# A change to a kernel

A Trainium2 kernel in Tile for eight cores. Each change is traced through the code before it is run; then its result is given, and at the end why.

## The inputs

From the reference program:

~~~python
kernel_name = 'mk_seq_postln_d1_jaxref_r8_bfee4a'
_drawn_inputs = setup_float32
def setup_float32(seed: int=0):
    np.random.seed(seed)
    _w = jnp.asarray
    def _L0_attn_setup():
        import jax, jax.numpy as jnp
        import numpy as np
        B, L, D, H = (2, 256, 128, 16)
        C = D // H
        SCALE = 1.0 / np.sqrt(D).astype(np.float32)
        key = jax.random.key(0)
        ks = jax.random.split(key, 5)
        return {'x': jax.random.normal(ks[0], (B, L, D), dtype=jnp.float32), 'w_qkv': jax.random.normal(ks[1], (3 * D, D), dtype=jnp.float32) * (1.0 / np.sqrt(D)), 'b_qkv': jax.random.normal(ks[2], (3 * D,), dtype=jnp.float32) * 0.02, 'w_o': jax.random.normal(ks[3], (D, D), dtype=jnp.float32) * (1.0 / np.sqrt(D)), 'b_o': jax.random.normal(ks[4], (D,), dtype=jnp.float32) * 0.02}
    _L0_attn_in = _L0_attn_setup()
    def _L0_ffn_setup():
        import jax, jax.numpy as jnp
        import numpy as np
        NUM_EXPERTS = 8
        N_EMBD = 128
        D_FF = 4 * N_EMBD
        B, S = (4, 256)
        key = jax.random.key(0)
        ks = jax.random.split(key, 6)
        x = jax.random.normal(ks[0], (B, S, N_EMBD), dtype=jnp.float32)
        gate_w = jax.random.normal(ks[1], (N_EMBD, NUM_EXPERTS), dtype=jnp.float32) * 0.02
        w1 = jax.random.normal(ks[2], (NUM_EXPERTS, N_EMBD, D_FF), dtype=jnp.float32) * 0.02
        b1 = jnp.zeros((NUM_EXPERTS, D_FF), dtype=jnp.float32)
        w2 = jax.random.normal(ks[3], (NUM_EXPERTS, D_FF, N_EMBD), dtype=jnp.float32) * 0.02
        b2 = jnp.zeros((NUM_EXPERTS, N_EMBD), dtype=jnp.float32)
        return {'x': x, 'gate_w': gate_w, 'w1': w1, 'b1': b1, 'w2': w2, 'b2': b2}
    _L0_ffn_in = _L0_ffn_setup()
    _d = {'L0_attn_x': _L0_attn_in['x'], 'L0_attn_w_qkv': _L0_attn_in['w_qkv'], 'L0_attn_b_qkv': _L0_attn_in['b_qkv'], 'L0_attn_w_o': _L0_attn_in['w_o'], 'L0_attn_b_o': _L0_attn_in['b_o'], 'L0_ffn_gate_w': _L0_ffn_in['gate_w'], 'L0_ffn_w1': _L0_ffn_in['w1'], 'L0_ffn_b1': _L0_ffn_in['b1'], 'L0_ffn_w2': _L0_ffn_in['w2'], 'L0_ffn_b2': _L0_ffn_in['b2']}
    _x0 = _d['L0_attn_x']
    _d['L0_attn_x'] = jax.random.normal(jax.random.fold_in(jax.random.key(0), 1), (8, 512, 128), dtype=_x0.dtype)
    del _x0
    return _d
def setup_float32(seed=0):
    import zlib
    import numpy as np
    out = dict(_drawn_inputs(seed))
    spreads = {'L0_ffn_b1': (0.0, 0.8), 'L0_ffn_b2': (0.0, 0.477)}
    factors = {'L0_attn_b_qkv': 4.89,
     'L0_attn_b_o': 5.421,
     'L0_ffn_gate_w': 3.068,
     'L0_ffn_w1': 6.179,
     'L0_ffn_w2': 5.617}
    for name, (base, spread) in spreads.items():
        noise = np.random.default_rng([zlib.crc32(name.encode()), seed]).standard_normal(out[name].shape)
        drawn = base * np.exp(spread * noise) if base else spread * noise
        out[name] = jnp.asarray(drawn.astype(out[name].dtype))
    for name, factor in factors.items():
        out[name] = (out[name] * factor).astype(out[name].dtype)
    return out
def setup_inputs():
    return {k: jnp.asarray(v).astype(jnp.bfloat16) for k, v in setup_float32(0).items()}
~~~

## The kernel

This version passes the check below.

~~~python
import numpy as np
import concourse.bass as bass
import concourse.tile as tile
from concourse import mybir
from concourse.libnrt import get_dma_mask_from_physical, PhysicalAddress, ArmIdentity
BF = mybir.dt.bfloat16
F16 = mybir.dt.float16
F32 = mybir.dt.float32
I32 = mybir.dt.int32
U32 = mybir.dt.uint32
AF = mybir.ActivationFunctionType
OP = mybir.AluOpType
AX = mybir.AxisListType
ET = mybir.EngineType
SCALE = float(1.0 / np.sqrt(128.0))
EPS = 1e-5
CAP = 96
NS = 3
CAPB = 64
SAFE = 36.0
def input_shard_spec():
    return {"L0_attn_x": (("core_a", "core_b", "hbm"), None, None)}
def phys_of(arm, logical):
    for k in range(128):
        a = ArmIdentity(arm.node_id_4 * 128 + k, n=512 if arm.node_id_4 else 128)
        if a.logical == logical:
            return k
    raise AssertionError
def kernel(tc, ins, outs):
    nc = tc.nc
    out = outs[0]
    x = ins["L0_attn_x"]
    wqkv, bqkv = ins["L0_attn_w_qkv"], ins["L0_attn_b_qkv"]
    wo, bo = ins["L0_attn_w_o"], ins["L0_attn_b_o"]
    gw, w1, b1, w2, b2 = (ins["L0_ffn_" + k] for k in ("gate_w", "w1", "b1", "w2", "b2"))
    ar = np.arange(128)
    cf = np.zeros((128, 3 * 128 + 4 + 8 + 8 + 8 + 4), np.float32)
    cf[:, 0:128] = np.eye(128)
    cf[:, 128:256] = ar[:, None] < ar[None, :]
    cf[:, 256:384] = (ar[:, None] // 8) == (ar[None, :] // 8)
    for i in range(4):
        cf[:, 384 + i] = ((ar // 8) % 4 == i)
    for e in range(8):
        cf[:, 388 + e] = ar + CAP * e
        cf[0, 396 + e] = CAP * e
        cf[0, 404 + e] = CAPB * e
    for b in range(4):
        cf[:, 412 + b] = ar + 128 * b
    cf_d = nc.inline_tensor(cf, name="constf")
    from contextlib import ExitStack
    with ExitStack() as st:
        P1 = st.enter_context(tc.tile_pool(name="p1", bufs=1))
        PW = st.enter_context(tc.tile_pool(name="pw", bufs=3))
        PP = st.enter_context(tc.tile_pool(name="pp", bufs=8))
        psS = st.enter_context(tc.tile_pool(name="psS", bufs=2, space=bass.MemoryType.PSUM))
        psN = st.enter_context(tc.tile_pool(name="psN", bufs=2, space=bass.MemoryType.PSUM))
        psM = st.enter_context(tc.tile_pool(name="psM", bufs=2, space=bass.MemoryType.PSUM))
        nc.scalar.preload_act_table_set("natural_log_exp_and_others")
        def T(shape, dt, name):
            return P1.tile(shape, dt, name=name)
        x_sb = T([128, 4, 128], BF, "x_sb")
        nc.sync.dma_start(out=x_sb[:], in_=x[0].rearrange("(p t) d -> p t d", p=128))
        wq_sb = T([128, 3, 128], BF, "wq_sb")
        nc.scalar.dma_start(out=wq_sb[:], in_=wqkv[:, :].rearrange("(t p) d -> p t d", p=128))
        bq_sb = T([128, 3], BF, "bq_sb")
        nc.sync.dma_start(out=bq_sb[:], in_=bqkv[:].rearrange("(t p) -> p t", p=128))
        cst = T([128, 416], F32, "cst")
        nc.sync.dma_start(out=cst[:], in_=cf_d[:, :])
        wo_sb = T([128, 128], BF, "wo_sb")
        nc.sync.dma_start(out=wo_sb[:], in_=wo[:, :])
        gw_sb = T([128, 8], BF, "gw_sb")
        nc.sync.dma_start(out=gw_sb[:], in_=gw[:, :])
        w1_sb = T([128, 8, 512], BF, "w1_sb")
        w10 = T([128, 8, 512], BF, "w10")
        nc.sync.dma_start(out=w1_sb[:], in_=w1[:, :, :].rearrange("e p f -> p e f"))
        nc.sync.dma_start(out=w10[:], in_=w1[:, 0:1, :].rearrange("e o f -> o e f").broadcast_to([128, 8, 512]))
        bo_sb = T([128, 1], BF, "bo_sb")
        nc.sync.dma_start(out=bo_sb[:], in_=bo[:].rearrange("(e o) -> e o", o=1))
        w1p = T([128, 8, 512], BF, "w1p")
        w2_sb = T([128, 8, 4, 128], BF, "w2_sb")
        b2_sb = T([8, 128], BF, "b2_sb")
        b2r = T([1, 8, 128], BF, "b2r")
        iof = T([128, 128], F32, "iof")
        idb = T([128, 128], BF, "idb")
        z32 = T([128, 512], BF, "z32")
        onz = T([128, 4, 32], BF, "onz")
        vz = T([128, 4, 4, 128], BF, "vz")
        mhalf = T([128, 2], F32, "mhalf")
        ebase = T([128, 8], F32, "ebase")
        onesb = T([128, 128], BF, "onesb")
        ones16 = T([128, 128], F16, "ones16")
        onr = T([128, 128], BF, "onr")
        iota8 = T([128, 8], U32, "iota8")
        iosl = T([128, 8 * CAP], F16, "iosl")
        sid = T([128, 8, 128], F16, "sid")
        sidB = T([128, 4, 128], F16, "sidB")
        posB = T([128, 128], F16, "posB")
        land = T([128, 8, 4, 128], BF, "land")
        bqf = T([128, 3], F32, "bqf")
        def transp(dst, srcs, copy, pool=None, tag="m"):
            ps = (pool or psM).tile([128, 512], BF, name="ps_t", tag=tag)
            for n, s in enumerate(srcs):
                nc.tensor.transpose(ps[:, n * 128:(n + 1) * 128], s, idb[:])
            copy(dst, ps[:, 0:128 * len(srcs)])
        x1b = T([128, 5, 128], BF, "x1b")
        xT = T([128, 512], BF, "xT")
        wT = T([128, 384], BF, "wT")
        qT = T([128, 512], BF, "qT")
        kT = T([128, 512], BF, "kT")
        kTm = T([128, 4, 512], BF, "kTm")
        def proj(k):
            ps = psM.tile([128, 512], F32, name="ps_q", tag="m")
            nc.tensor.matmul(ps[:], lhsT=wT[:, k * 128:(k + 1) * 128], rhs=xT[:], start=True, stop=True)
            return ps
        with tc.manual_schedule(engines={ET.Activation, ET.PE, ET.DVE, ET.Pool}):
            nc.gpsimd.iota(iof[:], pattern=[[1, 128]], base=0, channel_multiplier=-1, allow_small_or_imprecise_dtypes=True)
            nc.vector.memset(z32[:], 0.0)
            nc.vector.tensor_scalar(idb[:], iof[:], 0.0, None, op0=OP.is_equal)
            warm = psS.tile([128, 2, 512], F32, name="S")
            for k in range(8):
                nc.tensor.matmul(warm[:, k % 2, :], lhsT=z32[:, 0:128], rhs=z32[:], start=True, stop=True)
            nc.gpsimd.memset(vz[:].rearrange("p a b c -> p (a b c)").bitcast(U32), 0)
            nc.gpsimd.tensor_copy(bqf[:], bq_sb[:])
            nc.vector.memset(onz[:], 0.0)
            for i in range(4):
                nc.vector.memset(onz[:, i, 8 * i:8 * i + 8], 1.0)
            nc.vector.memset(mhalf[:], -0.5)
            nc.vector.memset(ebase[:], float(np.e))
            nc.vector.memset(onesb[:], 1.0)
            nc.vector.memset(ones16[:], 1.0)
            nc.vector.memset(x1b[:, :, 0:1], 1.0)
            nc.vector.memset(onr[:], 0.0)
            nc.vector.memset(onr[0:1, :], 1.0)
            nc.vector.memset(onr[32:33, :], 1.0)
            transp(xT[:], [x_sb[:, t, :] for t in range(4)], nc.vector.tensor_copy, psN, "nd")
            transp(wT[:, 128:256], [wq_sb[:, 1, :]], nc.scalar.copy)
            transp(wT[:, 0:128], [wq_sb[:, 0, :]], nc.scalar.copy, psN, "nd")
            psk = proj(1)
            psq = proj(0)
            nc.vector.tensor_scalar(kTm[:, 0, :], psk[:], bqf[:, 1:2], cst[:, 384:385], op0=OP.add, op1=OP.mult)
            nc.scalar.activation(qT[:], psq[:], AF.Identity, bias=bqf[:, 0:1])
            nc.scalar.activation(kT[:], psk[:], AF.Identity, bias=bqf[:, 1:2])
            transp(wT[:, 256:384], [wq_sb[:, 2, :]], nc.vector.tensor_copy)
        nc.sync.dma_start(out=w2_sb[:], in_=w2[:, :, :].rearrange("e (c p) d -> p e c d", p=128))
        nc.sync.dma_start(out=b2_sb[:], in_=b2[:, :])
        nc.sync.dma_start(out=b2r[:], in_=b2[:, :].rearrange("(o e) d -> o e d", o=1))
        def keep_warm(nd, n, first=False):
            for k in range(n):
                nc.tensor.matmul(nd[:, 256:512], lhsT=z32[:, 0:128], rhs=z32[:, 0:256], start=first, stop=first,
                                 skip_group_check=True)
        def v_proj():
            psv = psM.tile([128, 512], F32, name="ps_v", tag="m")
            for mc in range(4):
                sl = slice(mc * 128, (mc + 1) * 128)
                nc.tensor.matmul(psv[:, sl], lhsT=xT[:, sl], rhs=wT[:, 256:384], start=True, stop=True)
            for i in range(4):
                src = psv[:].rearrange("p (m j c) -> p m j c", m=4, j=4)[:, :, :, 8 * i:8 * i + 8]
                dst = vz[:, i].rearrange("p m (j c) -> p m j c", j=4)[:, :, :, 8 * i:8 * i + 8]
                nc.vector.tensor_copy(dst, src)
                if i < 3:
                    nc.vector.tensor_scalar(kTm[:, i + 1, :], kT[:], cst[:, 385 + i:386 + i], None, op0=OP.mult)
        WG = T([128, 136], BF, "WG")
        WGl = T([128, 8], BF, "WGl")
        XG = T([128, 136], BF, "XG")
        brow = T([128, 136], BF, "brow")
        csn = T([128, 8], F32, "csn")
        trib = T([128, 128], BF, "trib")
        blkb = T([128, 128], BF, "blkb")
        id16 = T([128, 128], F16, "id16")
        baser = T([128, 2, 8], BF, "baser")
        flag = T([128, 1], I32, "flag")
        fb = T([128, 1], F32, "fb")
        sq = T([128, 2, 512], BF, "sq")
        mm = T([128, 2], F32, "mm")
        bd = T([128, 1], F32, "bd")
        def pool_w1(es):
            for e in es:
                nc.gpsimd.tensor_tensor(w1p[:, e, :], w1_sb[:, e, :], w10[:, e, :], op=OP.subtract)
        def pool_a():
            nc.gpsimd.memset(brow[:], 0.0)
            nc.gpsimd.tensor_scalar(XG[:, 0:128], cst[:, 0:128], 2.0, None, op0=OP.mult)
            nc.gpsimd.tensor_scalar(XG[:, 128:136], gw_sb[:], 2.0, None, op0=OP.mult)
            nc.gpsimd.iota(iota8[:], pattern=[[1, 8]], base=0, channel_multiplier=0, allow_small_or_imprecise_dtypes=True)
            nc.gpsimd.iota(iosl[:], pattern=[[1, 8 * CAP]], base=0, channel_multiplier=0, allow_small_or_imprecise_dtypes=True)
            nc.gpsimd.iota(sid[:], pattern=[[CAP, 8], [0, 128]], base=0, channel_multiplier=1, allow_small_or_imprecise_dtypes=True)
            nc.gpsimd.iota(sidB[:], pattern=[[128, 4], [0, 128]], base=0, channel_multiplier=1, allow_small_or_imprecise_dtypes=True)
            nc.gpsimd.tensor_copy(trib[:], cst[:, 128:256])
            nc.gpsimd.tensor_copy(baser[:].rearrange("p a b -> p (a b)"), cst[:, 396:412])
            nc.gpsimd.tensor_copy(id16[:], cst[:, 0:128])
            nc.gpsimd.tensor_copy(blkb[:], cst[:, 256:384])
            nc.gpsimd.tensor_tensor(sq[:, 0, :], qT[:], qT[:], op=OP.mult)
            nc.gpsimd.tensor_tensor(sq[:, 1, :], kT[:], kT[:], op=OP.mult)
            pool_w1(range(6))
        def pool_b():
            pool_w1(range(6, 8))
            nc.sync.dma_start(out=w1p[0:1], in_=b1[:, :].rearrange("(o e) f -> o e f", o=1))
        def pool_c():
            nc.gpsimd.memset(land[:].rearrange("p a b c -> p (a b c)").bitcast(U32), 0)
        def derived_a():
            transp(WG[:, 0:128], [wo_sb[:]], nc.vector.tensor_copy)
            psg = psM.tile([128, 16], F32, name="ps_wg", tag="m")
            nc.tensor.matmul(psg[:, 0:8], lhsT=wo_sb[:], rhs=gw_sb[:], start=True, stop=True)
            nc.tensor.matmul(psg[:, 8:16], lhsT=onesb[:], rhs=gw_sb[:], start=True, stop=True)
            nc.vector.tensor_copy(WG[:, 128:136], psg[:, 0:8])
            nc.vector.tensor_tensor(WGl[:], psg[:, 0:8], WG[:, 128:136], op=OP.subtract)
            nc.vector.tensor_scalar(csn[:], psg[:, 8:16], -1.0, None, op0=OP.mult)
        def derived_b():
            psb = psM.tile([1, 136], F32, name="ps_br", tag="m")
            kw = dict(skip_group_check=True)
            nc.tensor.matmul(psb[:, 0:128], lhsT=bo_sb[:], rhs=idb[:], start=True, stop=False, **kw)
            nc.tensor.matmul(psb[:, 128:136], lhsT=bo_sb[:], rhs=gw_sb[:], start=False, stop=False, **kw)
            nc.tensor.matmul(psb[:, 128:136], lhsT=bq_sb[:, 2:3], rhs=WGl[:], start=False, stop=False, **kw)
            nc.tensor.matmul(psb[:], lhsT=bq_sb[:, 2:3], rhs=WG[:], start=False, stop=True, **kw)
            nc.vector.tensor_copy(brow[0:1, :], psb[:])
            nc.vector.tensor_tensor(brow[32:33, :], psb[:], brow[0:1, :], op=OP.subtract)
        def guard(n):
            ps = psM.tile([128, 512], F32, name="ps_bd", tag="m")
            nc.tensor.matmul(ps[:], lhsT=blkb[:], rhs=sq[:, n, :], start=True, stop=True)
            nc.vector.tensor_reduce(mm[:, n:n + 1], ps[:], axis=AX.X, op=OP.max)
            if n == 1:
                nc.vector.tensor_tensor(bd[:], mm[:, 0:1], mm[:, 1:2], op=OP.mult)
        def guard_diag():
            db = T([128, 128], BF, "db")
            nc.vector.tensor_scalar(db[:], idb[:], bd[:], None, op0=OP.mult)
            return db
        def guard_flag(db):
            ps2 = psM.tile([128, 128], F32, name="ps_bd2", tag="m")
            nc.tensor.matmul(ps2[:], lhsT=onesb[:], rhs=db[:], start=True, stop=True)
            bm = T([128, 1], F32, "bm")
            nc.vector.tensor_reduce(bm[:], ps2[:], axis=AX.X, op=OP.max)
            nc.vector.tensor_scalar(fb[:], bm[:], (SAFE / SCALE) ** 2, None, op0=OP.is_gt)
        headsT = T([128, 512], BF, "headsT")
        x1 = T([128, 5, 128], F32, "x1")
        pw_ = T([128, 5], F32, "pw_")
        oh = T([128, 5, 8], BF, "oh")
        yo = T([128, 4, 128], BF, "yo")
        perm = T([128, NS, 8 * CAP], BF, "perm")
        posT = T([128, NS * 128], F16, "posT")
        permB = T([128, 512], BF, "permB")
        permTB = T([128, 4, 128], BF, "permTB")
        xsB = T([128, 512], BF, "xsB")
        ysB = T([128, 4, 128], BF, "ysB")
        def qk(u):
            c, i, jp = u // 8, (u // 2) % 4, u % 2
            S = psS.tile([128, 2, 512], F32, name="S")
            for mc in range(4):
                for hh in range(2):
                    r = slice(32 * (2 * jp + hh), 32 * (2 * jp + hh) + 32)
                    nc.tensor.matmul(S[:, hh, mc * 128:(mc + 1) * 128], lhsT=kTm[r, i, mc * 128:(mc + 1) * 128],
                                     rhs=qT[r, c * 128:(c + 1) * 128], start=True, stop=True,
                                     tile_position=(32 * (2 * jp + hh), 0))
            pt = PP.tile([128, 2, 512], BF, name="pt")
            nc.scalar.activation(pt[:], S[:], AF.Exp, scale=SCALE)
            return pt
        def av(nd, i, pts):
            kw = dict(skip_group_check=True)
            for mc in range(4):
                for dn in range(2):
                    for j in range(4):
                        r = slice(32 * j, 32 * j + 32)
                        nc.tensor.matmul(nd[r, dn * 128:(dn + 1) * 128],
                                         lhsT=onz[:, i, :] if dn else vz[:, i, mc, r],
                                         rhs=pts[j // 2][:, j % 2, mc * 128:(mc + 1) * 128],
                                         start=(i == 0 and mc == 0 and dn == 0), stop=(i == 3 and mc == 3),
                                         tile_position=(0, 32 * j), **kw)
        def norm_rc(nd):
            rc = PW.tile([128, 128], F32, name="rc")
            nc.vector.reciprocal(rc[:], nd[:, 128:256])
            return rc
        def norm_mul(t, nd, rc):
            nc.vector.tensor_tensor(headsT[:, t * 128:(t + 1) * 128], nd[:, 0:128], rc[:], op=OP.mult)
        def z_mm(t, xt=None, ht=None, pool=None, tag="m"):
            sl = slice(t * 128, (t + 1) * 128)
            xt = xT[:, sl] if xt is None else xt
            ht = headsT[:, sl] if ht is None else ht
            pz = (pool or psM).tile([128, 136], F32, name="ps_z", tag=tag)
            kw = dict(skip_group_check=True)
            nc.tensor.matmul(pz[:], lhsT=xt, rhs=XG[:], start=True, stop=False, **kw)
            nc.tensor.matmul(pz[:], lhsT=onr[:], rhs=brow[:], start=False, stop=False, **kw)
            nc.tensor.matmul(pz[:, 128:136], lhsT=ht, rhs=WGl[:], start=False, stop=False, **kw)
            nc.tensor.matmul(pz[:], lhsT=ht, rhs=WG[:], start=False, stop=True, **kw)
            return pz
        def ln_stats(src, mv=None, rs=None):
            bs = PW.tile([128, 6], F32, name="bs")
            nc.vector.bn_stats(bs[:], src)
            mv = PW.tile([128, 2], F32, name="mv") if mv is None else mv
            nc.vector.bn_aggr(mv[:], bs[:])
            ve = PW.tile([128, 1], F32, name="ve")
            nc.vector.tensor_scalar(ve[:], mv[:, 1:2], EPS, None, op0=OP.add)
            rs = PW.tile([128, 1], F32, name="rs") if rs is None else rs
            nc.gpsimd.tensor_tensor(rs[:], ve[:], mhalf[:, 0:1], op=OP.pow)
            return mv, rs
        def onehot(t, pz, mv):
            L = PW.tile([128, 8], F32, name="L")
            nc.vector.scalar_tensor_tensor(L[:], csn[:], mv[:, 0:1], pz[:, 128:136], op0=OP.mult, op1=OP.add)
            mx = PW.tile([128, 8], F32, name="mx")
            nc.vector.max(mx[:], L[:])
            ix = PW.tile([128, 8], U32, name="ix")
            nc.vector.max_index(ix[:], mx[:], L[:])
            nc.vector.tensor_tensor(oh[:, t, :], iota8[:], ix[:, 0:1].broadcast_to([128, 8]), op=OP.is_equal)
            return L, mx
        def x1_out(t, pz, mv, rs, which):
            dst, lo = (x1b, 1) if which == 0 else (x1, 0)
            nc.vector.tensor_scalar(dst[:, t, lo:128], pz[:, lo:128], mv[:, 0:1], rs[:], op0=OP.subtract, op1=OP.mult)
        def prob_pow(L, mx, rs):
            Ls = PW.tile([128, 8], F32, name="Ls")
            nc.vector.tensor_scalar(Ls[:], L[:], mx[:, 0:1], rs[:], op0=OP.subtract, op1=OP.mult)
            ex = PW.tile([128, 8], F32, name="ex")
            nc.gpsimd.tensor_tensor(ex[:], ebase[:], Ls[:], op=OP.pow)
            return ex
        def prob_sum(t, ex):
            sm = PW.tile([128, 1], F32, name="sm")
            nc.vector.reduce_sum(sm[:], ex[:], axis=AX.X)
            nc.vector.reciprocal(pw_[:, t:t + 1], sm[:])
        def post_dve(t, pz):
            mv, rs = ln_stats(pz[:, 0:128])
            L, mx = onehot(t, pz, mv)
            x1_out(t, pz, mv, rs, 0)
            x1_out(t, pz, mv, rs, 1)
            return prob_pow(L, mx, rs)
        def rank_mm(t):
            pk = psM.tile([128, 8], F32, name="ps_k", tag="m")
            nc.tensor.matmul(pk[:], lhsT=onr[:], rhs=baser[:, t // NS, :], start=True, stop=False)
            for tt in range(t % NS):
                nc.tensor.matmul(pk[:], lhsT=onesb[:], rhs=oh[:, tt, :], start=False, stop=False)
            nc.tensor.matmul(pk[:], lhsT=trib[:], rhs=oh[:, t, :], start=False, stop=True)
            return pk
        def rank_dve(t, pk):
            jk = PW.tile([128, 8], F32, name="jk")
            pos = PW.tile([128, 1], F32, name="pos")
            nc.vector.scalar_tensor_tensor(jk[:], pk[:], 1.0, oh[:, t, :], op0=OP.mult, op1=OP.mult, accum_out=pos[:])
            if t < NS:
                nc.vector.tensor_scalar(perm[:, t, :], iosl[:], pos[:], None, op0=OP.is_equal)
            else:
                nc.vector.tensor_scalar(permB[:], iosl[:, 0:512], pos[:], None, op0=OP.is_equal)
            dp = PW.tile([128, 128], F16, name="dp")
            nc.vector.tensor_scalar(dp[:], id16[:], pos[:], None, op0=OP.mult)
            return dp
        def pos_mm(dp):
            pp = psM.tile([128, 128], F32, name="ps_p", tag="m")
            nc.tensor.matmul(pp[:], lhsT=ones16[:], rhs=dp[:], start=True, stop=True)
            return pp
        def pos_bc(t, pp):
            sl = slice(t * 128, (t + 1) * 128)
            nc.vector.tensor_copy(posT[:, sl], pp[:])
        def build_permT(t):
            sl = slice(128 * t, 128 * t + 128)
            pb = posT[0:CAP, sl].rearrange("p (o n) -> p o n", o=1).broadcast_to([CAP, 8, 128])
            nc.vector.tensor_tensor(permT[0:CAP, :, sl], pb, sid[0:CAP], op=OP.is_equal)
        xs = T([128, 8 * CAP], BF, "xs")
        permT = T([128, 8, NS * 128], BF, "permT")
        H = 4 * CAP
        def gather_mm(h):
            ps = psM.tile([128, H], F32, name="ps_g", tag="m")
            for t in range(NS):
                nc.tensor.matmul(ps[:], lhsT=x1b[:, t, :], rhs=perm[:, t, h * H:(h + 1) * H],
                                 start=(t == 0), stop=(t == NS - 1))
            return ps
        def gather_ev(h, ps):
            nc.scalar.copy(xs[:, h * H:(h + 1) * H], ps[:])
        def count_mm(ts):
            ps = psM.tile([128, 8], F32, name="ps_c", tag="m")
            for t in ts:
                nc.tensor.matmul(ps[:], lhsT=onesb[:], rhs=oh[:, t, :], start=(t == ts[0]), stop=(t == ts[-1]))
            return ps
        fb2 = T([128, 1], F32, "fb2")
        def overflow(ps, cap, prev, dst):
            cm = PW.tile([128, 1], F32, name="cm")
            nc.vector.tensor_reduce(cm[:], ps[:], axis=AX.X, op=OP.max)
            nc.vector.tensor_scalar(dst[:], cm[:], float(cap), prev[:], op0=OP.is_gt, op1=OP.max)
        def gather_b():
            ps = psM.tile([128, 512], F32, name="ps_g", tag="m")
            nc.tensor.matmul(ps[:], lhsT=x1b[:, 3, :], rhs=permB[:], start=True, stop=True)
            for k in range(2):
                sl = slice(256 * k, 256 * k + 256)
                nc.vector.tensor_copy(xsB[:, sl], ps[:, sl])
        def permT_b(dp):
            pp = psM.tile([128, 128], F32, name="ps_p", tag="m")
            nc.tensor.matmul(pp[:], lhsT=ones16[:], rhs=dp[:], start=True, stop=True)
            nc.vector.tensor_copy(posB[:], pp[:])
            pb = posB[:].rearrange("p (o n) -> p o n", o=1).broadcast_to([128, 4, 128])
            nc.vector.tensor_tensor(permTB[:], pb, sidB[:], op=OP.is_equal)
        def ffn1_b(k):
            S = psS.tile([128, 2, 512], F32, name="S")
            for e in range(4):
                for c in range(4):
                    o = (e % 2) * 256 + c * 64
                    nc.tensor.matmul(S[:, e // 2, o:o + 64], lhsT=w1p[:, 4 * k + e, c * 128:(c + 1) * 128],
                                     rhs=xsB[:, (4 * k + e) * 64:(4 * k + e) * 64 + 64], start=True, stop=True)
            h = PP.tile([128, 2, 512], BF, name="pt")
            nc.scalar.activation(h[:], S[:], AF.Gelu)
            return h
        def ffn2_b(ps, k, h):
            for q in range(2):
                r = slice(64 * q, 64 * q + 64)
                nc.tensor.matmul(ps[r, :, :], lhsT=onesb[0:1, 0:64], rhs=b2r[0:1, 4 * k + q:4 * k + 4:2, :],
                                 start=True, stop=False, tile_position=(0, 64 * q), skip_group_check=True)
            for e in range(4):
                q = 64 * (e % 2)
                for c in range(4):
                    o = (e % 2) * 256 + c * 64
                    nc.tensor.matmul(ps[q:q + 64, e // 2, :], lhsT=h[:, e // 2, o:o + 64],
                                     rhs=w2_sb[:, 4 * k + e, c, :], start=False, stop=(c == 3),
                                     tile_position=(0, q), skip_group_check=True)
            nc.vector.tensor_copy(ysB[:, 2 * k:2 * k + 2, :], ps[:])
        def combine_b(ps):
            for b in range(4):
                nc.tensor.matmul(ps, lhsT=permTB[:, b, :], rhs=ysB[:, b, :], start=(b == 0), stop=(b == 3))
            nc.vector.scalar_tensor_tensor(acc3[:], ps, pw_[:, 3:4], x1[:, 3, :], op0=OP.mult, op1=OP.add)
        hs = T([128, 8, 4, CAP], BF, "hs")
        def ffn1_sparse(e2):
            S = psS.tile([128, 2, 512], F32, name="S")
            for k in range(2):
                e = 2 * e2 + k
                for c in range(4):
                    nc.tensor.matmul(S[:, k, c * CAP:(c + 1) * CAP], lhsT=w1p[:, e, c * 128:(c + 1) * 128],
                                     rhs=xs[:, e * CAP:(e + 1) * CAP], start=True, stop=True)
            nc.scalar.activation(hs[:, 2 * e2:2 * e2 + 2].rearrange("p a b c -> p a (b c)"), S[:, :, 0:4 * CAP], AF.Gelu)
        ysb = T([128, 8, 128], BF, "ysb")
        def ffn2_sparse_mm(ps, h, ks):
            if ks[0] == 0:
                nc.tensor.matmul(ps[0:CAP].rearrange("p a b -> p (a b)"), lhsT=onesb[0:1, 0:CAP],
                                 rhs=b2r[0:1, 4 * h:4 * h + 4, :].rearrange("p a b -> p (a b)"), start=True, stop=False,
                                 skip_group_check=True)
            for k in ks:
                e = 4 * h + k
                for c in range(4):
                    nc.tensor.matmul(ps[0:CAP, k, :], lhsT=hs[:, e, c, :], rhs=w2_sb[:, e, c, :],
                                     start=False, stop=(c == 3), skip_group_check=True)
        def ffn2_sparse_ev(ps, h, copy):
            copy(ysb[0:CAP, 4 * h:4 * h + 4, :], ps[0:CAP])
        def combine_ps():
            return psS.tile([128, 2, 512], F32, name="S")
        def combine_mm(t, ps):
            for e in range(8):
                nc.tensor.matmul(ps, lhsT=permT[0:CAP, e, t * 128:(t + 1) * 128], rhs=ysb[0:CAP, e, :],
                                 start=(e == 0), stop=(e == 7))
            return ps
        def combine_acc(t, ps):
            a = PW.tile([128, 128], F32, name="acc_s")
            nc.vector.scalar_tensor_tensor(a[:], ps, pw_[:, t:t + 1], x1[:, t, :], op0=OP.mult, op1=OP.add)
            return a
        def ln_group(accs):
            n = len(accs)
            mv = PW.tile([128, n, 2], F32, name="mvg")
            bs = [PW.tile([128, 6], F32, name="bs") for _ in accs]
            for k, a in enumerate(accs):
                nc.vector.bn_stats(bs[k][:], a[:])
            for k in range(n):
                nc.vector.bn_aggr(mv[:, k, :], bs[k][:])
            ve = PW.tile([128, n], F32, name="veg")
            nc.vector.tensor_scalar(ve[:], mv[:, :, 1], EPS, None, op0=OP.add)
            rs = PW.tile([128, n], F32, name="rsg")
            nc.gpsimd.tensor_tensor(rs[:], ve[:], mhalf[:, 0:n], op=OP.pow)
            return [(mv[:, k, :], rs[:, k:k + 1]) for k in range(n)]
        def final_out(dst, a, mv, rs, eng=None):
            (eng or nc.vector).tensor_scalar(dst, a[:], mv[:, 0:1], rs, op0=OP.subtract, op1=OP.mult)
        x1T = T([128, 128], BF, "x1T")
        def x1_transpose(t):
            ps = psM.tile([128, 128], BF, name="ps_xt", tag="m")
            nc.tensor.transpose(ps[:], x1b[:, t, :], idb[:])
            nc.vector.tensor_copy(x1T[:], ps[:])
        def ffn1_dense(e2):
            S = psS.tile([128, 2, 512], F32, name="S")
            for k in range(2):
                e = e2 * 2 + k
                for c in range(4):
                    nc.tensor.matmul(S[:, k, c * 128:(c + 1) * 128], lhsT=w1p[:, e, c * 128:(c + 1) * 128],
                                     rhs=x1T[:], start=True, stop=True)
            h = PP.tile([128, 2, 512], BF, name="pt")
            nc.scalar.activation(h[:], S[:], AF.Gelu)
            return h
        acc3 = T([128, 128], F32, "acc3")
        mv3 = T([128, 2], F32, "mv3")
        rs3 = T([128, 1], F32, "rs3")
        def dense_init(t):
            G = PW.tile([128, 8], F32, name="G")
            nc.vector.tensor_scalar(G[:], oh[:, t, :], pw_[:, t:t + 1], None, op0=OP.mult)
            psg = psM.tile([8, 128], F32, name="ps_gt", tag="m")
            nc.tensor.transpose(psg[:], G[:], cst[:, 0:128])
            GT = PW.tile([8, 128], BF, name="GT")
            nc.vector.tensor_copy(GT[:], psg[:])
            psb = psM.tile([128, 128], F32, name="ps_b", tag="m")
            nc.tensor.matmul(psb[:], lhsT=GT[:], rhs=b2_sb[:], start=True, stop=True)
            acc = acc3
            nc.vector.tensor_tensor(acc[:], psb[:], x1[:, t, :], op=OP.add)
            return G, acc
        def ffn2_dense_mm(e2, h):
            psy = psM.tile([128, 2, 128], F32, name="ps_y", tag="m")
            for k in range(2):
                for c in range(4):
                    nc.tensor.matmul(psy[:, k, :], lhsT=h[:, k, c * 128:(c + 1) * 128], rhs=w2_sb[:, 2 * e2 + k, c, :],
                                     start=(c == 0), stop=(c == 3))
            return psy
        def ffn2_dense_acc(e2, psy, G, acc):
            for k in range(2):
                e = 2 * e2 + k
                nc.vector.scalar_tensor_tensor(acc[:], psy[:, k, :], G[:, e:e + 1], acc[:], op0=OP.mult, op1=OP.add)
        def ffn2_dense(e2, h, G, acc):
            ffn2_dense_acc(e2, ffn2_dense_mm(e2, h), G, acc)
        def exact_tile(t):
            qf = T([128, 128], BF, "qf")
            nc.vector.tensor_copy(qf[:], qT[:, bass.ds(t * 128, 128)])
            xf = T([128, 128], BF, "xf")
            nc.vector.tensor_copy(xf[:], xT[:, bass.ds(t * 128, 128)])
            ph = psM.tile([128, 128], F32, name="ps_h", tag="m")
            for j in range(4):
                for i in range(4):
                    r = slice(32 * j, 32 * j + 32)
                    d0 = 32 * j + 8 * i
                    S = psS.tile([128, 2, 512], F32, name="S")
                    nc.tensor.matmul(S[:, 0, :], lhsT=qf[r, :], rhs=kTm[r, i, :], start=True, stop=True,
                                     tile_position=(32 * j, 0))
                    m = PW.tile([128, 1], F32, name="em")
                    nc.vector.reduce_max(m[:], S[:, 0, :], axis=AX.X)
                    nm = PW.tile([128, 1], F32, name="enm")
                    nc.vector.tensor_scalar(nm[:], m[:], -SCALE, None, op0=OP.mult)
                    pe = PP.tile([128, 2, 512], BF, name="pt")
                    dn = PW.tile([128, 1], F32, name="edn")
                    nc.scalar.activation(pe[:, 0, :], S[:, 0, :], AF.Exp, bias=nm[:], scale=SCALE, accum_out=dn[:])
                    rd = PW.tile([128, 1], F32, name="erd")
                    nc.vector.reciprocal(rd[:], dn[:])
                    nc.vector.tensor_scalar(pe[:, 0, :], pe[:, 0, :], rd[:], None, op0=OP.mult)
                    pst = psM.tile([128, 512], BF, name="ps_et", tag="m")
                    for mc in range(4):
                        nc.tensor.transpose(pst[:, mc * 128:(mc + 1) * 128], pe[:, 0, mc * 128:(mc + 1) * 128], idb[:])
                    nc.vector.tensor_copy(pe[:, 1, :], pst[:])
                    for mc in range(4):
                        nc.tensor.matmul(ph[:, d0:d0 + 8], lhsT=pe[:, 1, mc * 128:(mc + 1) * 128],
                                         rhs=vz[:, i, mc, d0:d0 + 8], start=(mc == 0), stop=(mc == 3))
            hb = PW.tile([128, 128], BF, name="hb")
            nc.vector.tensor_copy(hb[:], ph[:])
            hf = T([128, 128], BF, "hf")
            transp(hf[:], [hb[:]], nc.vector.tensor_copy)
            prob_sum(4, post_dve(4, z_mm(4, xf[:], hf[:])))
            x1_transpose(4)
            G, acc = dense_init(4)
            for e2 in range(4):
                ffn2_dense(e2, ffn1_dense(e2), G, acc)
            yt = T([128, 128], BF, "yt")
            ln_stats(acc[:], mv3, rs3)
            final_out(yt[:], acc, mv3, rs3[:])
            nc.vector.tensor_copy(yo[:, bass.ds(t, 1), :].rearrange("p o d -> p (o d)"), yt[:])
        def exact_all():
            with tc.For_i(0, 4, 1) as t:
                exact_tile(t)
        with tc.manual_schedule(engines={ET.Activation, ET.PE, ET.DVE, ET.Pool}):
            nds, ex, dp = {}, {}, {}
            def new_nd(c):
                nds[c] = psN.tile([128, 512], F32, name="nd", tag="nd")
                return nds[c]
            pts = {0: qk(0), 1: qk(1)}
            pool_a()
            v_proj()
            keep_warm(new_nd(0), 6, True)
            def attn_qk(u):
                if u < 32:
                    pts[u] = qk(u)
            def attn_av(P):
                c, i = P // 4, P % 4
                av(nds[c], i, (pts.pop(2 * P), pts.pop(2 * P + 1)))
            warm_n = {0: 4, 2: 0, 3: 0}
            for P in range(15):
                c, i = P // 4 - 1, P % 4
                attn_qk(2 * P + 2)
                if i == 0 and P > 0:
                    new_nd(P // 4)
                if P == 1:
                    derived_b()
                if P in (2, 3):
                    guard(P - 2)
                if P == 5:
                    guard_flag(db)
                if c >= 0 and i == 2:
                    dp[c] = rank_dve(c, rank_mm(c))
                    prob_sum(c, ex[c])
                if c >= 0 and i == 3:
                    pos_bc(c, pos_mm(dp[c]))
                keep_warm(nds[P // 4], warm_n.get(P, 2), i == 0)
                attn_qk(2 * P + 3)
                attn_av(P)
                if P == 0:
                    derived_a()
                if i == 3:
                    norm_mul(P // 4, nds[P // 4], norm_rc(nds[P // 4]))
                if c >= 0 and i == 0:
                    ex[c] = post_dve(c, z_mm(c))
                    if c == 0:
                        pool_b()
                    if c == 1:
                        pool_c()
                if P in (9, 13):
                    build_permT(c - 1)
                if P == 3:
                    db = guard_diag()
            attn_av(15)
            rc3 = norm_rc(nds[3])
            gather_ev(0, gather_mm(0))
            gather_ev(1, gather_mm(1))
            norm_mul(3, nds[3], rc3)
            pp2 = pos_mm(dp[2])
            cn = count_mm(range(NS))
            pz = z_mm(3, None, None, psN, "nd")
            pos_bc(2, pp2)
            overflow(cn, CAP, fb, fb2)
            ffn1_sparse(0)
            ffn1_sparse(1)
            mv, rs = ln_stats(pz[:, 0:128])
            L, mx = onehot(3, pz, mv)
            x1_out(3, pz, mv, rs, 0)
            ffn1_sparse(2)
            ys0 = psN.tile([128, 4, 128], F32, name="ps_ys", tag="nd")
            ffn2_sparse_mm(ys0, 0, (0, 1))
            dpB = rank_dve(3, rank_mm(3))
            ffn1_sparse(3)
            gather_b()
            ex3 = prob_pow(L, mx, rs)
            x1_out(3, pz, mv, rs, 1)
            ffn2_sparse_mm(ys0, 0, (2, 3))
            hB = [ffn1_b(0)]
            ffn2_sparse_ev(ys0, 0, nc.scalar.copy)
            hB.append(ffn1_b(1))
            permT_b(dpB)
            build_permT(2)
            ys1 = psN.tile([128, 4, 128], F32, name="ps_ys", tag="nd")
            ffn2_sparse_mm(ys1, 1, (0, 1, 2, 3))
            overflow(count_mm([3]), CAPB, fb2, flag)
            ffn2_sparse_ev(ys1, 1, nc.scalar.copy)
            ffn2_b(psM.tile([128, 2, 128], F32, name="ps_y3", tag="m"), 0, hB[0])
            prob_sum(3, ex3)
            ffn2_b(psM.tile([128, 2, 128], F32, name="ps_y3", tag="m"), 1, hB[1])
            cb0 = combine_ps()
            a0 = combine_acc(0, combine_mm(0, cb0[:, 0, 0:128]))
            a1 = combine_acc(1, combine_mm(1, cb0[:, 1, 0:128]))
            f0, f1 = ln_group([a0, a1])
            cb1 = combine_ps()
            combine_mm(2, cb1[:, 1, 0:128])
            combine_b(cb1[:, 0, 0:128])
            a2 = combine_acc(2, cb1[:, 1, 0:128])
            f2 = ln_stats(a2[:])
            final_out(yo[:, 0, :], a0, *f0, nc.gpsimd)
            final_out(yo[:, 1, :], a1, *f1)
            ln_stats(acc3[:], mv3, rs3)
            final_out(yo[:, 2, :], a2, f2[0], f2[1][:])
            rv = nc.values_load(flag[0:1, 0:1], min_val=0, max_val=1, skip_runtime_bounds_check_because="0 or 1 by is_gt")
            with tc.If(rv > 0, preferred_fallthrough_block=False):
                exact_all()
            final_out(yo[:, 3, :], acc3, mv3, rs3[:])
        with tc.collective(replica_groups=[list(range(8))], shared_outs=[land[:]], sems=1) as cc:
            (sem,) = cc.sems
            for arm in tc.SwitchCoreId([ET.Pool], n=128):
                rank = arm.logical % 8
                base = arm.logical - rank
                root = phys_of(arm, base)
                if rank != 0:
                    pa = PhysicalAddress.from_phys(root)
                    cc.remote_dma(land[:, rank], yo[:], remote_sem=sem, pid=pa.pnc, routing_id=pa.rid,
                                  dma_engine_mask=get_dma_mask_from_physical(int(arm) % 128, root))
                else:
                    cc.wait_entry_barrier(synchronizes=[land[:]])
                    inc = 0
                    for r in range(1, 8):
                        inc += bin(get_dma_mask_from_physical(phys_of(arm, base + r), int(arm) % 128)).count("1")
                    cc.wait_inc(sem, inc, acquire=[land[:]])
        ov = out[:, :, :].rearrange("r (p t) d -> p r t d", p=128)
        nc.sync.dma_start(out=ov[:, 0], in_=yo[:])
        nc.scalar.dma_start(out=ov[:, 1:8], in_=land[:, 1:8])
~~~

## The check

Each version is built for the chip and then run in the instruction-level simulator with its race detector on. The run must end, and the outputs must be finite and agree with the reference within bounds. A version can fail by a data race, a semaphore race, a deadlock, NaN or inf, wrong values, a read of memory that it has not written, or a refusal by the build. The simulator fills memory that was never written with NaN and refuses most reads of bytes that still belong to an earlier tile. Tile gives a tile its slot at its first write; tiles of one tag take their slots in the order in which the code first writes them, while other ready work may be reordered; a deadlock over slots is found when the kernel is built.

## Change 1, to the kernel above

~~~diff
--- before.py
+++ after.py
@@ -79,13 +79,14 @@
         w1p = T([128, 8, 512], BF, "w1p")
         w2_sb = T([128, 8, 4, 128], BF, "w2_sb")
         b2_sb = T([8, 128], BF, "b2_sb")
-        b2r = T([1, 8, 128], BF, "b2r")
+        b2bc = T([128, 8, 128], BF, "b2bc")
+        one0 = T([128, 128], BF, "one0")
         iof = T([128, 128], F32, "iof")
         idb = T([128, 128], BF, "idb")
         z32 = T([128, 512], BF, "z32")
         onz = T([128, 4, 32], BF, "onz")
         vz = T([128, 4, 4, 128], BF, "vz")
-        mhalf = T([128, 2], F32, "mhalf")
+        mhalf = T([128, 3], F32, "mhalf")
         ebase = T([128, 8], F32, "ebase")
         onesb = T([128, 128], BF, "onesb")
         ones16 = T([128, 128], F16, "ones16")
@@ -97,6 +98,7 @@
         posB = T([128, 128], F16, "posB")
         land = T([128, 8, 4, 128], BF, "land")
         bqf = T([128, 3], F32, "bqf")
+        bm0 = T([128, 1], F32, "bm0")
         def transp(dst, srcs, copy, pool=None, tag="m"):
             ps = (pool or psM).tile([128, 512], BF, name="ps_t", tag=tag)
             for n, s in enumerate(srcs):
@@ -108,17 +110,15 @@
         qT = T([128, 512], BF, "qT")
         kT = T([128, 512], BF, "kT")
         kTm = T([128, 4, 512], BF, "kTm")
-        def proj(k):
-            ps = psM.tile([128, 512], F32, name="ps_q", tag="m")
-            nc.tensor.matmul(ps[:], lhsT=wT[:, k * 128:(k + 1) * 128], rhs=xT[:], start=True, stop=True)
-            return ps
         with tc.manual_schedule(engines={ET.Activation, ET.PE, ET.DVE, ET.Pool}):
             nc.gpsimd.iota(iof[:], pattern=[[1, 128]], base=0, channel_multiplier=-1, allow_small_or_imprecise_dtypes=True)
             nc.vector.memset(z32[:], 0.0)
             nc.vector.tensor_scalar(idb[:], iof[:], 0.0, None, op0=OP.is_equal)
             warm = psS.tile([128, 2, 512], F32, name="S")
-            for k in range(8):
-                nc.tensor.matmul(warm[:, k % 2, :], lhsT=z32[:, 0:128], rhs=z32[:], start=True, stop=True)
+            def warm_up(n, w):
+                for _ in range(n):
+                    nc.tensor.matmul(warm[:, 0, 0:w], lhsT=z32[:, 0:128], rhs=z32[:, 0:w], start=True, stop=True)
+            warm_up(4, 512)
             nc.gpsimd.memset(vz[:].rearrange("p a b c -> p (a b c)").bitcast(U32), 0)
             nc.gpsimd.tensor_copy(bqf[:], bq_sb[:])
             nc.vector.memset(onz[:], 0.0)
@@ -130,20 +130,31 @@
             nc.vector.memset(ones16[:], 1.0)
             nc.vector.memset(x1b[:, :, 0:1], 1.0)
             nc.vector.memset(onr[:], 0.0)
+            nc.vector.memset(one0[:], 0.0)
+            nc.vector.memset(one0[0:1, :], 1.0)
             nc.vector.memset(onr[0:1, :], 1.0)
             nc.vector.memset(onr[32:33, :], 1.0)
+            nc.gpsimd.tensor_tensor(bm0[:], bqf[:, 1:2], cst[:, 384:385], op=OP.mult)
             transp(xT[:], [x_sb[:, t, :] for t in range(4)], nc.vector.tensor_copy, psN, "nd")
+            warm_up(1, 256)
             transp(wT[:, 128:256], [wq_sb[:, 1, :]], nc.scalar.copy)
             transp(wT[:, 0:128], [wq_sb[:, 0, :]], nc.scalar.copy, psN, "nd")
-            psk = proj(1)
-            psq = proj(0)
-            nc.vector.tensor_scalar(kTm[:, 0, :], psk[:], bqf[:, 1:2], cst[:, 384:385], op0=OP.add, op1=OP.mult)
-            nc.scalar.activation(qT[:], psq[:], AF.Identity, bias=bqf[:, 0:1])
-            nc.scalar.activation(kT[:], psk[:], AF.Identity, bias=bqf[:, 1:2])
-            transp(wT[:, 256:384], [wq_sb[:, 2, :]], nc.vector.tensor_copy)
+            warm_up(2, 256)
+            psk = [psM.tile([128, 256], F32, name="ps_k0", tag="m") for _ in range(2)]
+            for h in range(2):
+                nc.tensor.matmul(psk[h][:], lhsT=wT[:, 128:256], rhs=xT[:, 256 * h:256 * h + 256], start=True, stop=True)
+            psq = psN.tile([128, 512], F32, name="ps_q", tag="nd")
+            nc.tensor.matmul(psq[:], lhsT=wT[:, 0:128], rhs=xT[:], start=True, stop=True)
+            warm_up(4, 256)
+            nc.vector.tensor_scalar(kTm[:, 0, 0:256], psk[0][:], bqf[:, 1:2], cst[:, 384:385], op0=OP.add, op1=OP.mult)
+            nc.scalar.activation(kTm[:, 0, 256:512], psk[1][:], AF.Identity, bias=bm0[:], scale=cst[:, 384:385])
+            nc.scalar.activation(qT[:, 0:128], psq[:, 0:128], AF.Identity, bias=bqf[:, 0:1])
+            for h in range(2):
+                nc.vector.tensor_scalar(kT[:, 256 * h:256 * h + 256], psk[h][:], bqf[:, 1:2], None, op0=OP.add)
+            transp(wT[:, 256:384], [wq_sb[:, 2, :]], nc.vector.tensor_copy, psN, "nd")
         nc.sync.dma_start(out=w2_sb[:], in_=w2[:, :, :].rearrange("e (c p) d -> p e c d", p=128))
         nc.sync.dma_start(out=b2_sb[:], in_=b2[:, :])
-        nc.sync.dma_start(out=b2r[:], in_=b2[:, :].rearrange("(o e) d -> o e d", o=1))
+        nc.sync.dma_start(out=b2bc[:], in_=b2[:, :].rearrange("(o e) d -> o e d", o=1).broadcast_to([128, 8, 128]))
         def keep_warm(nd, n, first=False):
             for k in range(n):
                 nc.tensor.matmul(nd[:, 256:512], lhsT=z32[:, 0:128], rhs=z32[:, 0:256], start=first, stop=first,
@@ -153,12 +164,14 @@
             for mc in range(4):
                 sl = slice(mc * 128, (mc + 1) * 128)
                 nc.tensor.matmul(psv[:, sl], lhsT=xT[:, sl], rhs=wT[:, 256:384], start=True, stop=True)
+            nc.vector.tensor_scalar(kTm[:, 1, :], kT[:], cst[:, 385:386], None, op0=OP.mult)
             for i in range(4):
                 src = psv[:].rearrange("p (m j c) -> p m j c", m=4, j=4)[:, :, :, 8 * i:8 * i + 8]
                 dst = vz[:, i].rearrange("p m (j c) -> p m j c", j=4)[:, :, :, 8 * i:8 * i + 8]
                 nc.vector.tensor_copy(dst, src)
-                if i < 3:
-                    nc.vector.tensor_scalar(kTm[:, i + 1, :], kT[:], cst[:, 385 + i:386 + i], None, op0=OP.mult)
+                if i < 2:
+                    nc.vector.tensor_scalar(kTm[:, i + 2, :], kT[:], cst[:, 386 + i:387 + i], None, op0=OP.mult)
+            nc.vector.tensor_scalar(qT[:, 128:512], psq[:, 128:512], bqf[:, 0:1], None, op0=OP.add)
         WG = T([128, 136], BF, "WG")
         WGl = T([128, 8], BF, "WGl")
         XG = T([128, 136], BF, "XG")
@@ -325,7 +338,9 @@
                 nc.tensor.matmul(pk[:], lhsT=onesb[:], rhs=oh[:, tt, :], start=False, stop=False)
             nc.tensor.matmul(pk[:], lhsT=trib[:], rhs=oh[:, t, :], start=False, stop=True)
             return pk
-        def rank_dve(t, pk):
+        def rank_dve(t, pk, fill=None):
+            if fill:
+                fill()
             jk = PW.tile([128, 8], F32, name="jk")
             pos = PW.tile([128, 1], F32, name="pos")
             nc.vector.scalar_tensor_tensor(jk[:], pk[:], 1.0, oh[:, t, :], op0=OP.mult, op1=OP.mult, accum_out=pos[:])
@@ -393,7 +408,7 @@
         def ffn2_b(ps, k, h):
             for q in range(2):
                 r = slice(64 * q, 64 * q + 64)
-                nc.tensor.matmul(ps[r, :, :], lhsT=onesb[0:1, 0:64], rhs=b2r[0:1, 4 * k + q:4 * k + 4:2, :],
+                nc.tensor.matmul(ps[r, :, :], lhsT=one0[:, 0:64], rhs=b2bc[:, 4 * k + q:4 * k + 4:2, :],
                                  start=True, stop=False, tile_position=(0, 64 * q), skip_group_check=True)
             for e in range(4):
                 q = 64 * (e % 2)
@@ -417,11 +432,11 @@
                                      rhs=xs[:, e * CAP:(e + 1) * CAP], start=True, stop=True)
             nc.scalar.activation(hs[:, 2 * e2:2 * e2 + 2].rearrange("p a b c -> p a (b c)"), S[:, :, 0:4 * CAP], AF.Gelu)
         ysb = T([128, 8, 128], BF, "ysb")
+        def b2_mm(ps, h):
+            nc.tensor.matmul(ps[0:CAP].rearrange("p a b -> p (a b)"), lhsT=one0[:, 0:CAP],
+                             rhs=b2bc[:, 4 * h:4 * h + 4, :].rearrange("p a b -> p (a b)"), start=True, stop=False,
+                             skip_group_check=True)
         def ffn2_sparse_mm(ps, h, ks):
-            if ks[0] == 0:
-                nc.tensor.matmul(ps[0:CAP].rearrange("p a b -> p (a b)"), lhsT=onesb[0:1, 0:CAP],
-                                 rhs=b2r[0:1, 4 * h:4 * h + 4, :].rearrange("p a b -> p (a b)"), start=True, stop=False,
-                                 skip_group_check=True)
             for k in ks:
                 e = 4 * h + k
                 for c in range(4):
@@ -455,6 +470,10 @@
             return [(mv[:, k, :], rs[:, k:k + 1]) for k in range(n)]
         def final_out(dst, a, mv, rs, eng=None):
             (eng or nc.vector).tensor_scalar(dst, a[:], mv[:, 0:1], rs, op0=OP.subtract, op1=OP.mult)
+        def final_act(dst, a, mv, rs):
+            nm = PW.tile([128, 1], F32, name="nm")
+            nc.vector.scalar_tensor_tensor(nm[:], mv[:, 0:1], -1.0, rs, op0=OP.mult, op1=OP.mult)
+            nc.scalar.activation(dst, a[:], AF.Identity, bias=nm[:], scale=rs)
         x1T = T([128, 128], BF, "x1T")
         def x1_transpose(t):
             ps = psM.tile([128, 128], BF, name="ps_xt", tag="m")
@@ -593,54 +612,55 @@
                     build_permT(c - 1)
                 if P == 3:
                     db = guard_diag()
+            nc.scalar.preload_act_table_set("gelu_and_others")
             attn_av(15)
             rc3 = norm_rc(nds[3])
             gather_ev(0, gather_mm(0))
             gather_ev(1, gather_mm(1))
             norm_mul(3, nds[3], rc3)
+            pz = z_mm(3, None, None, psN, "nd")
+            ffn1_sparse(0)
+            ffn1_sparse(1)
+            ys0 = psN.tile([128, 4, 128], F32, name="ps_ys", tag="nd")
+            b2_mm(ys0, 0)
             pp2 = pos_mm(dp[2])
             cn = count_mm(range(NS))
-            pz = z_mm(3, None, None, psN, "nd")
-            pos_bc(2, pp2)
-            overflow(cn, CAP, fb, fb2)
-            ffn1_sparse(0)
-            ffn1_sparse(1)
             mv, rs = ln_stats(pz[:, 0:128])
             L, mx = onehot(3, pz, mv)
             x1_out(3, pz, mv, rs, 0)
             ffn1_sparse(2)
-            ys0 = psN.tile([128, 4, 128], F32, name="ps_ys", tag="nd")
-            ffn2_sparse_mm(ys0, 0, (0, 1))
-            dpB = rank_dve(3, rank_mm(3))
+            dpB = rank_dve(3, rank_mm(3), lambda: x1_out(3, pz, mv, rs, 1))
             ffn1_sparse(3)
             gather_b()
             ex3 = prob_pow(L, mx, rs)
-            x1_out(3, pz, mv, rs, 1)
-            ffn2_sparse_mm(ys0, 0, (2, 3))
-            hB = [ffn1_b(0)]
+            pos_bc(2, pp2)
+            overflow(cn, CAP, fb, fb2)
+            ffn2_sparse_mm(ys0, 0, (0, 1, 2, 3))
+            hB = [ffn1_b(0), ffn1_b(1)]
             ffn2_sparse_ev(ys0, 0, nc.scalar.copy)
-            hB.append(ffn1_b(1))
+            ys1 = psN.tile([128, 4, 128], F32, name="ps_ys", tag="nd")
+            b2_mm(ys1, 1)
+            ffn2_sparse_mm(ys1, 1, (0, 1, 2, 3))
+            ffn2_sparse_ev(ys1, 1, nc.scalar.copy)
             permT_b(dpB)
             build_permT(2)
-            ys1 = psN.tile([128, 4, 128], F32, name="ps_ys", tag="nd")
-            ffn2_sparse_mm(ys1, 1, (0, 1, 2, 3))
-            overflow(count_mm([3]), CAPB, fb2, flag)
-            ffn2_sparse_ev(ys1, 1, nc.scalar.copy)
+            cnB = count_mm([3])
             ffn2_b(psM.tile([128, 2, 128], F32, name="ps_y3", tag="m"), 0, hB[0])
+            overflow(cnB, CAPB, fb2, flag)
             prob_sum(3, ex3)
             ffn2_b(psM.tile([128, 2, 128], F32, name="ps_y3", tag="m"), 1, hB[1])
             cb0 = combine_ps()
+            cb1 = combine_ps()
             a0 = combine_acc(0, combine_mm(0, cb0[:, 0, 0:128]))
+            combine_b(cb1[:, 0, 0:128])
             a1 = combine_acc(1, combine_mm(1, cb0[:, 1, 0:128]))
-            f0, f1 = ln_group([a0, a1])
-            cb1 = combine_ps()
-            combine_mm(2, cb1[:, 1, 0:128])
-            combine_b(cb1[:, 0, 0:128])
-            a2 = combine_acc(2, cb1[:, 1, 0:128])
+            f0, f3, f1 = ln_group([a0, acc3, a1])
+            a2 = combine_acc(2, combine_mm(2, cb1[:, 1, 0:128]))
+            final_act(yo[:, 0, :], a0, *f0)
+            final_act(yo[:, 1, :], a1, *f1)
+            nc.vector.tensor_copy(mv3[:], f3[0])
+            nc.vector.tensor_copy(rs3[:], f3[1])
             f2 = ln_stats(a2[:])
-            final_out(yo[:, 0, :], a0, *f0, nc.gpsimd)
-            final_out(yo[:, 1, :], a1, *f1)
-            ln_stats(acc3[:], mv3, rs3)
             final_out(yo[:, 2, :], a2, f2[0], f2[1][:])
             rv = nc.values_load(flag[0:1, 0:1], min_val=0, max_val=1, skip_runtime_bounds_check_because="0 or 1 by is_gt")
             with tc.If(rv > 0, preferred_fallthrough_block=False):
~~~

### Trace

1. The diff, in order.
- `b2r` is replaced by `b2bc` [128,8,128] and `one0`. `mhalf` grows to 3 columns, and `bm0` is new.
- `proj` is removed. `warm_up` writes only bank half 0 of `warm` (tag S).
- `psk` becomes two tag-"m" tiles of 256 fp32, and `psq` moves to tag "nd". `kTm[:,0]`, `qT` and `kT` are written in pieces, and the wT value transpose moves to "nd".
- The `b2bc` DMA is a broadcast load.
- `v_proj` reorders the `kTm` writes and now writes `qT[:, 128:512]`.
- `rank_dve` gets `fill`.
- `ffn2_b` and the new `b2_mm` use `one0` with `b2bc`.
- `final_act` is new.
- The tail adds an activation table preload and reorders `pos_mm`, `count_mm`, `z_mm`, `pos_bc`, `overflow` and the ffn2, combine and layer-norm calls, over tags "m", "nd" and "S".

2. Bias operands. `one0` is 1 on row 0 and 0 elsewhere, written by DVE memsets before use. `b2bc` is filled on all 128 partitions by its DMA. The product is therefore b2 once, with K = 128 and no unwritten row. For `ps[r]` the column tile is 64q, as before. `b2_mm(ys0, 0)` starts the bank, and the later matmuls use start=False. One `start=True` covers the four 128-column regions of that bank, which agrees with the first-matmul rule. `b2_mm(ys1, 1)` precedes its four experts as well. This closes.

3. Preamble slots. Tag "nd" (2 slots) takes the xT transpose, the wT q transpose, `psq`, then the wT v transpose. The third needs the xT copy on DVE, and the fourth needs a slot freed by the scalar copy of q. Tag "m" takes the wT k transpose, `psk[0]`, then `psk[1]` after the scalar copy of k. `psv` then needs `psk[0]`, which is released after the `kT` write for h=0 on DVE, before `v_proj`'s DVE work. `new_nd(0)` can take the v transpose's slot or that of `psq`. Neither release depends on the keep-warm matmuls. No cycle here.

4. `kTm[:, 0, 256:512]` is Identity(k*mask + b*mask), with `bm0` written by Pool from `bqf` and `cst`. It equals (k+b)*mask. `bqf` is copied on Pool just before, and Tile orders that dependency. The values agree.

5. Who writes `qT[:, 128:512]` before its first read? The writer is the last line of `v_proj`. `qk(0)` and `qk(1)` have c=0 and read columns 0:128 only. The main block, however, reads `pts = {0: qk(0), 1: qk(1)}`, then `pool_a()`, then `v_proj()`. `pool_a` contains `nc.gpsimd.tensor_tensor(sq[:, 0, :], qT[:], qT[:], op=OP.mult)`, over all 512 columns. In code order this read precedes the write of columns 128:512. Tile builds dependencies from access history in trace order, so the later DVE write is held behind the Pool read as a WAR, and the Pool read has no producer for 384 columns. Those bytes are unwritten at the read. This is one fault, met when the simulator runs.

6. `mhalf[:, 0:n]` with n = 3 needs three columns, which the new shape gives. `ln_group([a0, acc3, a1])` runs after `combine_b` has written `acc3`. `mv3` and `rs3` are copied before the If, where `exact_tile` may reuse them, and after it `final_out(yo[:, 3, :], ...)` reads them, as intended. Closed.

7. Tail, tag "nd". `pz` takes the slot of nds[2], `ys0` that of nds[3], freed by `norm_mul(3, ...)`. `ys1` needs the release of `pz`. Its last reader is `x1_out(3, pz, mv, rs, 1)`, run through `fill`, which lies before `ys1` in code order. On its own this tag has no cycle.

8. Tail, tag "m", two slots. `gather_mm(0)` and `gather_mm(1)` take both, and the scalar copies in `gather_ev` free both. Then `pp2 = pos_mm(dp[2])` takes one slot and `cn = count_mm(range(NS))` the other. When are they freed? The only reader of `pp2` is `pos_bc(2, pp2)`, and the only reader of `cn` is `overflow(cn, CAP, fb, fb2)`. Both are DVE work. The old code placed these two calls before `rank_mm(3)`. The new code has them after `ex3 = prob_pow(L, mx, rs)`.

9. Does another "m" tile come between? Code order after `cn` is: `ln_stats`, `onehot`, `x1_out`, `ffn1_sparse(2)` (tag S), then `dpB = rank_dve(3, rank_mm(3), ...)`. `rank_mm` opens `pk = psM.tile([128, 8], F32, name="ps_k", tag="m")` and its first matmul needs a slot. Both belong to `pp2` and `cn`. That matmul waits for `pos_bc` or `overflow` on DVE.

10. Can DVE reach those lines first? The block is `tc.manual_schedule(engines={ET.Activation, ET.PE, ET.DVE, ET.Pool})`, which the code uses to fix the order of all four engines. On DVE, `rank_dve(3, pk)` comes first: after `fill()`, `scalar_tensor_tensor(jk[:], pk[:], ...)` reads `pk`. It waits for the PE matmul into `pk`, which waits for a slot freed by a later DVE instruction. The region keeps DVE's instructions in the written order, so the later `tensor_copy` of `pos_bc` cannot pass it. `gather_b` also opens a "m" tile before the releases, so the shortage is not confined to one line.

11. Could a third bank help? psS uses 2×2 banks, psN 2 and psM 2, for all eight banks, and psM is declared with `bufs=2`. No other slot exists for tag "m". The cycle closes with no data dependence.

12. Weighing. The slot cycle over `pp2`, `cn` and `ps_k` holds on every schedule that keeps the written order, and slot deadlocks are found when the kernel is built. The unwritten `qT` read of step 5 would be met only in a run, so it ranks second. The forecast is a deadlock at the build.

Verdict before the run: it deadlocks (chance of passing: 2 in 100).

### Result

The version deadlocked.

~~~text
concourse.bass_interp.DeadlockException: Deadlock detected!
Tile ps_k_1436 (needed by I-1437, InstMatmult from kernel.py::336) is waiting for a slot of tag 'm' of pool 'psM' (bufs=2); all of that tag's slots are held by ps_c_1406, ps_p_1404.
If the tiles on a line above must be live at the same time, raise bufs= for their tag or give some of them another tag.
Core 0, ins I-1438, InstMatmult from kernel.py::339 deadlocked waiting for instruction I-1437, InstMatmult from kernel.py::336 to start in instruction I-1438
Core 0, ins I-1442, InstTensorScalarPtr from kernel.py::346 deadlocked waiting for instruction I-1438, InstMatmult from kernel.py::339 to complete in instruction I-1442
Core 0, ins I-1443, InstTensorScalarPtr from kernel.py::350 deadlocked waiting for instruction I-1442, InstTensorScalarPtr from kernel.py::346 to complete in instruction I-1443
Core 0, ins I-1445, InstTensorScalarPtr from kernel.py::352 deadlocked waiting for instruction I-1442, InstTensorScalarPtr from kernel.py::346 to complete in instruction I-1445
Core 0, ins I-1445, InstTensorScalarPtr from kernel.py::352 deadlocked waiting for instruction I-1443, InstTensorScalarPtr from kernel.py::350 to start in instruction I-1445
Core 0, ins I-1447, InstMatmult from kernel.py::431 deadlocked waiting for instruction I-1438, InstMatmult from kernel.py::339 to start in instruction I-1447
Core 0, ins I-1448, InstMatmult from kernel.py::431 deadlocked waiting for instruction I-1447, InstMatmult from kernel.py::431 to start in instruction I-1448
Core 0, ins I-1449, InstMatmult from kernel.py::431 deadlocked waiting for instruction I-1447, InstMatmult from kernel.py::431 to start in instruction I-1449
Core 0, ins I-1450, InstMatmult from kernel.py::431 deadlocked 
~~~

## Trying a fix

Steps 8 to 10 found this: `ps_k_1436` of `rank_mm(3)` (I-1437) lacks a slot while `ps_p_1404` is `pp2` and `ps_c_1406` is `cn`, both released only by later DVE lines. Both readers must precede `rank_mm(3)`. Step 5's unwritten `qT` read also needs mending, by running `v_proj()` first.

~~~diff
--- before.py
+++ after.py
@@ -570,6 +570,6 @@
                 return nds[c]
             pts = {0: qk(0), 1: qk(1)}
+            v_proj()
             pool_a()
-            v_proj()
             keep_warm(new_nd(0), 6, True)
             def attn_qk(u):
@@ -629,4 +629,6 @@
             L, mx = onehot(3, pz, mv)
             x1_out(3, pz, mv, rs, 0)
+            pos_bc(2, pp2)
+            overflow(cn, CAP, fb, fb2)
             ffn1_sparse(2)
             dpB = rank_dve(3, rank_mm(3), lambda: x1_out(3, pz, mv, rs, 1))
@@ -634,6 +636,4 @@
             gather_b()
             ex3 = prob_pow(L, mx, rs)
-            pos_bc(2, pp2)
-            overflow(cn, CAP, fb, fb2)
             ffn2_sparse_mm(ys0, 0, (0, 1, 2, 3))
             hB = [ffn1_b(0), ffn1_b(1)]
~~~

DVE now reads `pp2` and `cn` before it waits for `pk`, so `ps_k` and the tile of `gather_b` find slots. The later tags m, nd and S free their slots in order. With `v_proj()` first, Pool's square of `qT` waits for all 512 columns; `v_proj` needs nothing from `pool_a`, so no cycle arises. The remaining risk is the second table preload or another fault the deadlock hid. A pass is likely. Chance of passing: 86 in 100.

The patched version passed the check.

The patched version passed the check; it was not run on a chip. It cures the slot cycle and orders the `qT` write before Pool's read; no run tested the `v_proj()` swap alone. "Both readers must precede `rank_mm(3)`" is false: with only `pos_bc` moved, `ps_k` and the tile of `gather_b` take turns in its slot. The early `overflow` thus gives up more of the change's deferral than needed.

## Why change 1 failed

The rule comes from the pool's `bufs=2` and the manual schedule: a tile keeps its slot until its last reader, and each engine keeps the written order. A release written, on its own engine, behind work that itself waits for that slot never comes if no other slot of the tag can come free. The kernel before the change opened the same two tiles, but called `pos_bc` and `overflow` before `rank_mm(3)`.

The second fault has its own rule: Tile holds a read behind a write only if the write comes earlier in code order. Before the change one activation wrote all of `qT` in the preamble, ahead of `pool_a`. The change left columns 128:512 to `v_proj`, so its write has to be traced before the read in `pool_a`.

On a chip. The build stops while the instructions are being ordered, so no program exists and nothing reaches a chip.

The trace in hindsight. The forecast was right. Steps 8 to 10 decided it, and the message names the same three tiles. Step 11's bank sum holds: 2×2 + 2 + 2 = 8. One sentence there is false: step 11 ends by saying that the cycle closes with no data dependence. One of its edges is a data dependence, the DVE read of `pk` that waits for the matmul into `pk`, as step 10 says.

No run showed step 5 by itself: the build of the failing version stopped before any run. By the printed lines it is a second fault, since `pool_a` reads all 512 columns of `qT` and `v_proj` writes 128:512 later in code order. The patched version calls `v_proj()` first, so it does not have it.

To carry over. When a change moves the reader of a PSUM tile later under a manual schedule, follow that tag's slots in the written order from the tile's fill to its new last reader, giving back each slot whose last reader comes earlier. If a tile first written there finds no slot until that reader has run, and the reader stands, on its own engine, behind work that waits for that tile, the order cannot be built.
